# A change to a kernel

A Trainium2 kernel in raw Bass. Each change is traced through the code before it is run; then its result is given, and at the end why.

## The inputs

From the reference program:

~~~python
kernel_name = 'mk_decoder_preln_d1_seqx_r8_5a46d4'
~~~

The reference program's inputs, by name, type and shape:

~~~text
x: float32 [32, 128, 128]
ctx_1024: float32 [32, 128, 128]
L0_attn_W_attn: float32 [384, 128]
L0_attn_b_attn: float32 [384]
L0_attn_W_proj: float32 [128, 128]
L0_attn_b_proj: float32 [128]
L0_xattn_Wk: float32 [128, 128]
L0_xattn_Wv: float32 [128, 128]
L0_xattn_bv: float32 [128]
L0_xattn_Wq: float32 [128, 128]
L0_xattn_bq: float32 [128]
L0_xattn_Wo: float32 [128, 128]
L0_xattn_bo: float32 [128]
L0_ffn_router_w: float32 [8, 128]
L0_ffn_w_gate: float32 [8, 128, 256]
L0_ffn_w_up: float32 [8, 128, 256]
L0_ffn_w_down: float32 [8, 256, 128]
L0_ffn_sw_gate: float32 [128, 256]
L0_ffn_sw_up: float32 [128, 256]
L0_ffn_sw_down: float32 [256, 128]
L0_ffn_gate_w: float32 [1, 128]
~~~

## The kernel

This version passes the check below. Parts that the changes do not touch are left out, as marked.

~~~python
from contextlib import ExitStack
import concourse.bass as bass
from concourse import mybir
fp32 = mybir.dt.float32
fp32r = mybir.dt.float32r
bf16 = mybir.dt.bfloat16
u32 = mybir.dt.uint32
ALU = mybir.AluOpType
ACT = mybir.ActivationFunctionType
AX = mybir.AxisListType
B = 32
T = 128
C = 128
NH = 16
# ... lines 15 to 17 left out
HJ = 4
NJ = NH // HJ
HR = 3 * HD
KR = HJ * HR
VW = 32
VH = VW // 2
VP = 3 * VH
E = 8
FF = 256
NE = E + 1
FT = FF // 128
# ... lines 29 to 35 left out
SPARE = E - 1
XROWS = E * REG + SPARE * T
TRASH = 2 * B * T
RW = 132
# ... lines 40 to 42 left out
ORDER = {
# ... lines 44 to 49 left out
    "POOL": [
        ("scatter", -3, 0, None),
        ("weights", -24, None, None),
# ... lines 53 to 55 left out
    ],
    "PE": [
        ("scores", -3, None, None),
        ("turn_ffn", -10, None, None),
        ("xscores", -8, None, None),
        ("turn_y", -6, None, None),
        ("values", -5, None, None),
        ("xout", -9, None, None),
        ("turn_x2", -7, None, None),
        ("scores_t", -4, None, None),
        ("router", -10, None, None),
        ("attn_out", -6, None, None),
        ("project_v", -1, None, None),
# ... lines 69 to 75 stand in the diff
        ("turn_max", -3, None, None),
        ("turn_xprobs", -8, None, None),
    ],
    "ACT": [
        ("xscores", -9, None, None),
        ("turn_x2", -8, None, None),
        ("rstd_ffn", -10, None, None),
        ("exps", -5, 0, None),
        ("exps", -5, 1, None),
        ("project_v", -2, None, None),
        ("exps", -5, 2, None),
        ("exps", -5, 3, None),
        ("turn_x", 0, None, 0),
        ("rstd_x", 3, None, 0),
        ("turn_max", -4, None, None),
        ("xproject", -8, None, None),
# ... lines 92 to 98 stand in the diff
        ("turn_y", -6, None, None),
        ("copy", -3, 3, None),
        ("values", -5, None, None),
    ],
    "DVE": [
        ("split", -37, None, None),
        ("row_max", 0, 1, None),
        ("xscores", -5, None, None),
        ("xout", -6, None, None),
        ("row_max", 0, 2, None),
        ("row_max", 0, 3, None),
        ("turn_xprobs", -5, None, None),
        ("router", -7, None, None),
        ("attn_out", -3, None, None),
        ("tall_sums", -2, None, None),
        ("norm_x_stats", 8, None, 0),
        ("turn_x", 1, None, 0),
# ... lines 116 to 129 stand in the diff
END_SLOT = B - min(ahead for name, ahead, _, _ in ENTRIES if name not in LATE)
def timeline(engine):
    for s in range(FIRST_SLOT, END_SLOT):
        for name, ahead, part, which in ORDER[engine]:
            b = s + ahead
            if 0 <= b < LATE.get(name, B) and (which is None or b % GB == which):
                yield (name, b // GB if name in GROUP_STAGES else b) + (() if part is None else (part,))
SCORE_BANKS = 4
SLOT = [(0, 0, 512), (1, 0, 512), (2, 0, 512), (3, 0, 512)]
ROUTE_CONSTS = 4 + 2 * E + 4
CONSTS = 15
FIRST_CONSTS = 4
STORES = 2
W_LOADS = 15
BANK = {"turn_xprobs": 1, "turn_x": 0, "turn_y": 0, "xproject": 3, "attn_out": 3, "values": 1, "xscores": 3, "turn_ffn": 2, "xout": 2, "turn_max": 2, "project_v": 0, "tall_sums": 1, "router": 2, "turn_x2": 0, "ranks": 0, "project": (2, 0)}
# ... lines 145 to 154 left out
FILL, FILLS = bank_fills()
# ... lines 156 to 159 left out
def score_bank(item, j):
    return (NJ * BURST[item] + j) % SCORE_BANKS
def build(nc, x, ctx_in, W_attn, b_attn, W_proj, b_proj, Wk, Wv, bv, Wq, bq, Wo, bo, router_w,
          w_gate, w_up, w_down, sw_gate, sw_up, sw_down, gate_w, rope, lo_sign, out):
    ctx = ExitStack()
    with ctx:
        def sb(name, shape, dt=fp32):
            return ctx.enter_context(nc.sbuf_tensor(name, shape, dt))
        def sem(name):
            return ctx.enter_context(nc.semaphore(name))
# ... lines 170 to 186 left out
        vst = sb("vst", [T, GB * NH * VW])
# ... lines 188 to 222 left out
        rank = sb("rank", [T, GB, E])
# ... lines 224 to 232 left out
        tab = sb("tab", [T, 4, E])
        tabrow = sb("tabrow", [1, 2, 128], u32)
        padpos = sb("padpos", [T, E], u32)
        ident = sb("ident", [128, 128])
# ... lines 237 to 245 left out
        rope4 = sb("rope4", [HD // 2, 2, T])
        rope_rows = sb("rope_rows", [HD // 2, 128])
        one_row = sb("one_row", [1, 128])
        wqk = sb("wqk", [C, 2, C])
        wvT = sb("wvT", [C, C]); wpT = sb("wpT", [C, C]); woT = sb("woT", [C, C])
        wrT = sb("wrT", [C, NE])
        wA = sb("wA", [C, C])
        wM = sb("wM", [C, C])
        bqA = sb("bqA", [C, 1])
        bias1 = sb("bias1", [T, C])
        bias2 = sb("bias2", [T, C])
        wd = sb("wd", [128, NE, FT, C])
        flat = probs[:].rearrange("p r h t -> p (r h t)")
        raw = flat[:, 0:12 * C].rearrange("p (k c) -> p k c", c=C)
# ... lines 260 to 266 stand in the diff
        ramps = sb("ramps", [T, 32], u32)
        wgs_raw = flat[:, 3072:3072 + 2 * FF]
        ramp32 = sb("ramp32", [T, 32])
        ypair = x3T[:].rearrange("p (b c) -> p b c", b=B)
        wgu_raw = [m[:, 0:4 * 2 * FF].rearrange("p (e f) -> p e f", e=4) for m in (vst[:], flat)]
        xload = sb("xload", [T, XL, RW])
        xload_i = xload[:].bitcast(u32)
        padrow = sb("padrow", [T, E + SPARE, RW])
        padrow_i = padrow[:].bitcast(u32)
        xe_hi = xe[:, 0]
        xe_lo = xe[:, 1]
        yload = wide[:, 0:B * 2 * C].bitcast(fp32).rearrange("p (b r) -> p b r", b=B)
        vflat = vst[:]
        xsilu = vflat[:, 0:768].rearrange("p (n f) -> p n f", n=3)
        xh = vflat[:, 768:1536].rearrange("p (n f) -> p n f", n=3)
        xhT = flat[:, 3 * FT * 512:3 * FT * 512 + 768].rearrange("p (n f) -> p n f", n=3)
        ybuf = ctx_t
        cmp32 = vflat[:, 1536:1536 + E * 32].rearrange("p (e k) -> p e k", e=E)
        xs = nc.dram_tensor("xs", (XROWS, RW), fp32).ap()
        ys = nc.dram_tensor("ys", (TRASH + (E + SPARE) * T, C), fp32).ap()
        SC = [ctx.enter_context(nc.psum_tensor(f"ps_scores{i}", [T, 512], fp32)) for i in range(SCORE_BANKS)]
        PS, PT = SC[0:2], SC[2:4]
        PM = [ctx.enter_context(nc.psum_tensor(f"ps_shared{i}", [T, 512], fp32)) for i in range(8 - SCORE_BANKS)] + SC[4:]
        x_in = [sem("x_in0"), sem("x_in1")]
        w_in = sem("w_in"); wd_in = sem("wd_in"); wgu_in = [sem("wgu_in0"), sem("wgu_in1")]
        ctx_loaded = [sem(f"ctx_loaded{i}") for i in range(4)]
        out_written = sem("out_written")
        filled = [sem(f"bank_filled{i}") for i in range(len(SLOT))]
        drained = [sem(f"bank_drained{i}") for i in range(len(SLOT))]
        set_filled = [sem(f"set_filled{i}") for i in range(4)]; set_drained = [sem(f"set_drained{i}") for i in range(4)]
        const_ready = sem("const_ready"); arranged = sem("arranged"); pool_step = sem("pool_step"); setup_done = sem("setup_done")
        dve_step = sem("dve_step"); heads_cleared = sem("heads_cleared"); ones_set = sem("ones_set"); act_step = sem("act_step")
        x_stats = sem("x_stats"); x_rstd = sem("x_rstd"); x_centred = sem("x_centred"); x_normed = sem("x_normed")
        x_part = sem("x_part"); x_ln = sem("x_ln");
# ... lines 301 to 313 left out
        tables = sem("tables"); table_ready = sem("table_ready"); pad_ready = sem("pad_ready")
        tabled = sem("tabled"); route_step = sem("route_step"); consts_cast = sem("consts_cast"); wgs_in = sem("wgs_in")
        wgs_split = sem("wgs_split"); wgu_hi_done = sem("wgu_hi_done"); wgu_split = sem("wgu_split")
# ... lines 317 to 326 left out
        class Waits:
# ... lines 328 to 330 left out
            def ge(self, s, n):
                if n > self.passed.get(s, 0):
                    self.engine.wait_ge(s, n)
                    self.passed[s] = n
            def bank_free(self, item):
# ... lines 336 to 339 left out
                self.ge(drained[slot], n)
                return PM[bank][:, first:first + width]
            def bank_filled(self, item):
# ... lines 343 to 345 left out
                return PM[bank][:, first:first + width], drained[slot]
            def bank_read(self, item):
# ... lines 348 to 350 left out
                self.ge(drained[bank], n + 1)
            def scores_free(self, item):
                for j in reversed(range(NJ)):
                    last = NJ * BURST[item] + j - SCORE_BANKS
                    if last >= 0:
                        (name, b), k = BURSTS[last // NJ], last % NJ
                        if name == "scores_t":
                            self.ge(exped, NJ * b + k + 1)
                        elif k < 2:
                            self.ge(maxed, NJ * b + k + 1)
                        else:
                            self.ge(copied, 2 * b + k - 1)
                return [SC[score_bank(item, j)] for j in range(NJ)]
# ... lines 364 to 369 left out
        def _(sp):
# ... lines 371 to 394 left out
            def project(g, n):
# ... lines 396 to 398 left out
                w.ge(scored_t, NJ * GB * (g - 1))
# ... lines 400 to 402 left out
            def turn_max(b):
                w.bank_read(("turn_max", b))
                w.ge(scored_t, NJ * (b - 1))
# ... lines 406 to 412 left out
            sp.wait_ge(pad_ready, 2)
            for j in range(SPARE):
                sp.dma_start(xs[E * REG + j * T:E * REG + (j + 1) * T, :], padrow[:, E + j, :]).then_inc(pad_in, 16)
            sp.wait_ge(pad_in, 16 * SPARE)
            sp.wait_ge(tables, 1)
            for e in range(E):
                row = sp.value_load(padpos[0:1, e:e + 1], min_val=0, max_val=XROWS - T)
                sp.dma_start(xs[bass.ds(row, T), :], padrow[:, e, :]).then_inc(padded, 16)
# ... lines 421 to 424 left out
            sp.wait_ge(table_ready, 1)
            for i in range(TILES):
                if i >= XL:
                    sp.wait_ge(y_written[(i - XL) % 4], 16 * ((i - XL) // 4 + 1))
                row = sp.value_load(tabrow[0:1, 1, i:i + 1], min_val=0, max_val=XROWS - T)
# ... lines 430 to 442 left out
        def _(pool):
# ... lines 444 to 449 left out
            def norm_x_rows(g):
# ... lines 451 to 455 left out
                pool.tensor_tensor(xn1[:], xn1[:], rs1[:].rearrange("p (u a) -> p u a", a=1).broadcast_to([T, GB, C]), ALU.mult)\
# ... lines 457 to 462 left out
            def diagonal(m):
                const(pool.memset(m[:], 0.0))
                const(pool.affine_select(out=m[:], in_=m[:], compare_op=ALU.not_equal, fill=1.0, base=0,
                                         pattern=[[-1, 128]], channel_multiplier=1))
            diagonal(ident)
# ... lines 468 to 472 left out
            for j in range(4):
                r = slice(32 * j, 32 * (j + 1))
                const(pool.affine_select(out=causal[r, 0], in_=causal[r, 0], compare_op=ALU.is_ge, fill=MASKED, base=0,
                                         pattern=[[32, 4], [-1, T]], channel_multiplier=1))
                const(pool.affine_select(out=causal[r, 1], in_=causal[r, 1], compare_op=ALU.is_ge, fill=HIDDEN, base=0,
                                         pattern=[[-32, 4], [1, T]], channel_multiplier=-1))
# ... lines 479 to 486 left out
            const(pool.affine_select(out=tri16[:], in_=tri16[:], compare_op=ALU.is_gt, fill=0.0, base=0,
                                     pattern=[[1, 128]], channel_multiplier=-1))
# ... lines 489 to 494 left out
            const(pool.iota(rowid[:], pattern=[[1, 2], [2 * T, GB]], base=0, channel_multiplier=2))
            const(pool.iota(ids[:], pattern=[[0, 1]], base=0, channel_multiplier=1))
            pool.iota(ramps[:], pattern=[[128, 32]], base=0, channel_multiplier=0).then_inc(const_ready, 1)
            def norm_x(g):
                if g > 0:
                    norm_x_rows(g)
                part = res[:, g * GB:(g + 1) * GB, :]
                w.ge(x_normed, g + 1)
                if g == 0:
                    pool.wait_ge(setup_done, 1)
                pool.tensor_tensor(part, part, bias1[:].rearrange("p (a c) -> p a c", a=1).broadcast_to([T, GB, C]), ALU.add)\
                    .then_inc(xbias_added, 1)
            def scatter(b, k):
                g, u = b // GB, b % GB
                w.ge(routed, g + 1)
                pool.indirect_dma_start(out=xs, out_offset=bass.IndirectOffsetOnAxis(ap=posu[:, g % 2, k, u:u + 1], axis=0),
                                        in_=xrow[:, g % 2, k, u, :], in_offset=None).then_inc(scattered[g % 2][u], 16)
            def attn_out(b):
                w.bank_read(("attn_out", b))
# ... lines 514 to 523 stand in the diff
                pool.wait_ge(xe_y, i + 1)
                pool.indirect_dma_start(out=ys, out_offset=bass.IndirectOffsetOnAxis(ap=xload_i[:, i % XL, C + 1:C + 2], axis=0),
                                        in_=ybuf[:, i % 4, :], in_offset=None).then_inc(y_written[i % 4], 16)
            for g in range(NG):
                pool.wait_ge(y_loaded[g], 16)
                pool.wait_ge(xb_split, g + 1)
                pool.tensor_tensor(ypair[:, g * GB:(g + 1) * GB, :], yload[:, g * GB:(g + 1) * GB, 0:C],
                                   yload[:, g * GB:(g + 1) * GB, C:2 * C], ALU.add).then_inc(y_paired, 1)
        @block.tensor
        def _(pe):
            w = Waits(pe)
            pe.wait_ge(const_ready, FIRST_CONSTS)
            pe.wait_ge(w_in, 16 * W_LOADS)
            for k in range(3):
                pe.transpose(PM[0][:, k * C:(k + 1) * C], wa[:, k, :], ident[:])
            pe.transpose(PM[0][:, 3 * C:4 * C], wsq[:, 0, :], ident[:]).then_inc(set_filled[0], 1)
            pe.transpose(PM[1][:, 0:C], wsq[:, 4, :], ident[:])
            pe.transpose(PM[1][:, C:C + NE], wr[:], ident[0:NE, 0:NE])
            pe.wait_ge(arranged, 2)
            for k in range(2):
                mm = pe.matmul(PM[1][:, 2 * C + k:2 * C + k + 1], brow[:, k, :], one_row[:, 0:1], start=True, stop=True)
            mm.then_inc(set_filled[1], 1)
            pe.matmul(PM[2][:, 0:C], wsq[:, 3, :], wsq[:, 1, :], start=True, stop=True)
            pe.matmul(PM[2][:, C:C + 1], wsq[:, 1, :], cols[:, 2:3], start=True, stop=True)
            pe.matmul(PM[2][:, 2 * C:4 * C], rope_rows[:], rope4[:].rearrange("p k t -> p (k t)"), start=True, stop=True).then_inc(set_filled[2], 1)
# ... lines 549 to 551 left out
            pe.matmul(PM[3][:, 0:C], wsq[:, 2, :], woT[:], start=True, stop=True)
            pe.matmul(PM[3][:, C:2 * C], bcol[:, 0, :], wpT[:], start=True, stop=False)
            pe.matmul(PM[3][:, C:2 * C], one_row[:], rows[:, 0, :], start=False, stop=True)
            pe.matmul(PM[3][:, 2 * C:3 * C], bcol[:, 1, :], woT[:], start=True, stop=False)
            pe.matmul(PM[3][:, 2 * C:3 * C], one_row[:], rows[:, 1, :], start=False, stop=True).then_inc(set_filled[3], 1)
            def turn_x(g):
                bank = w.bank_free(("turn_x", g))
                w.ge(x_normed, g + 1)
                for u in range(GB):
                    mm = pe.transpose(bank[:, u * T:(u + 1) * T], xn1[:, u, :], ident[:])
                mm.then_inc(put_bank(("turn_x", g)), 1)
# ... lines 563 to 575 left out
            def scores(b):
# ... lines 577 to 580 left out
                for j in range(NJ):
# ... lines 582 to 585 left out
                for j in range(NJ):
                    r = slice(32 * j, 32 * (j + 1))
                    for a in range(4):
                        keys = T - 32 * a
                        mm = pe.matmul(bank[j][32 * a:32 * (a + 1), :].rearrange("p (i t) -> p i t", i=HJ)[:, :, 32 * a:], ident16[r, r],
                                       causal[r, 0, a, 32 * a:].rearrange("p (i t) -> p i t", i=1).broadcast_to([32, HJ, keys]),
                                       start=False, stop=True, skip_group_check=True)
                    mm.then_inc(scored, 1)
            def turn_max(b):
                bank = w.bank_free(("turn_max", b))
                w.ge(maxed, NJ * (b + 1))
                pe.transpose(bank[0:NH, 0:T], negmax[:, b % 2, :], ident[:]).then_inc(put_bank(("turn_max", b)), 1)
            def scores_t(b):
# ... lines 599 to 603 left out
                for j in range(NJ):
                    pe.matmul(bank[j][:], one_row4[32 * j:32 * j + 1, :], max_row[32 * j:32 * j + 1, b % 2, :], start=True, stop=False)
                pe.wait_ge(q_placed[g % 2], 16 * HJ * (g // 2 + 1))
                for j in range(NJ):
                    r = slice(32 * j, 32 * (j + 1))
                    pe.matmul(bank[j][:], qk[r, g % 2, 1, ts], q_heads[r, g % 2, :, ts], start=False, stop=True)
                for j in range(NJ):
                    r = slice(32 * j, 32 * (j + 1))
                    for a in range(4):
                        last = 32 * (a + 1)
                        mm = pe.matmul(bank[j][32 * a:last, :].rearrange("p (i t) -> p i t", i=HJ)[:, :, 0:last], ident16[r, r],
                                       causal[r, 1, a, 0:last].rearrange("p (i t) -> p i t", i=1).broadcast_to([32, HJ, last]),
                                       start=False, stop=True, skip_group_check=True)
                    mm.then_inc(scored_t, 1)
            def values(b):
                bank = w.bank_free(("values", b))
                w.ge(exped, NJ * (b + 1))
                w.bank_read(("project_v", b))
                for r in range(2):
                    for half in range(2):
                        for i in range(4):
                            pair = half * 4 + i
                            mm = pe.matmul(bank[VW * i:VW * (i + 1), half * T:(half + 1) * T],
                                           v_pairs[:, b % 4, pair, r * VH:r * VH + VW], probs[:, b % 2, 2 * pair + r, :],
                                           start=(r == 0 and half == 0), stop=(r == 1 and half == 1), skip_group_check=True)
                mm.then_inc(put_bank(("values", b)), 1)
            def tall_sums(b):
                bank = w.bank_free(("tall_sums", b))
                w.bank_read(("values", b))
                for half in range(2):
                    mm = pe.transpose(bank[:, half * T:(half + 1) * T], yu[:, half * T:(half + 1) * T], ident[:])
                mm.then_inc(put_bank(("tall_sums", b)), 1)
            def turn_y(b):
                bank = w.bank_free(("turn_y", b))
                w.bank_read(("tall_sums", b))
                pe.transpose(bank[:, 0:T], yn[:], ident[:]).then_inc(put_bank(("turn_y", b)), 1)
# ... lines 640 to 643 left out
            def turn_x2(b):
# ... lines 645 to 647 left out
                pe.transpose(bank[:, 0:T], xn2[:], ident[:])
                pe.transpose(bank[:, T:2 * T], ctx_t[:, b % 4, :], ident[:])\
# ... lines 650 to 661 left out
            def turn_xprobs(b):
                bank = w.bank_free(("turn_xprobs", b))
                w.bank_read(("xscores", b))
                pe.transpose(bank[:, 0:T], xprobs[:], ident[:]).then_inc(put_bank(("turn_xprobs", b)), 1)
            def xout(b):
                bank = w.bank_free(("xout", b))
                w.bank_read(("turn_xprobs", b))
                pe.matmul(bank[:, 0:C], xprobsT[:], cm[:, b % 2, :], start=True, stop=True)\
                    .then_inc(put_bank(("xout", b)), 1)
            def turn_ffn(b):
                bank = w.bank_free(("turn_ffn", b))
                w.ge(xn3_ready, b + 1)
                pe.transpose(bank[:, 0:T], xrow[:, (b // GB) % 2, 0, b % GB, 0:C], ident[:]).then_inc(put_bank(("turn_ffn", b)), 1)
            def router(b):
                bank = w.bank_free(("router", b))
                w.bank_read(("turn_ffn", b))
                pe.matmul(bank[:, 0:NE], x3T[:, b * T:(b + 1) * T], wrT[:], start=True, stop=True).then_inc(put_bank(("router", b)), 1)
            def ranks(g):
                bank = w.bank_free(("ranks", g))
# ... lines 681 to 684 left out
                pe.matmul(bank[:, GB * E:GB * E + E], ones16[:], nxt, start=True, stop=True).then_inc(put_bank(("ranks", g)), 1)
            def gate_up(g):
                k = g % 2
                pe.wait_ge(xb_split, g + 1)
                if g == 0:
                    pe.wait_ge(wgs_split, 1)
                    pe.wait_ge(maxed, NJ * B)
                    pe.wait_ge(copied, 2 * B)
                    pe.wait_ge(exped, NJ * B)
                if g == AHEAD:
                    pe.wait_ge(xe_h, TILES)
                    pe.wait_ge(xe_split, TILES)
                for f in range(FT):
                    w.ge(h_ready, FT * (g - 1) + f + 1)
                    for dst, col, done in ((PS[f], f * 128, gate_done), (PT[f], FF + f * 128, up_done)):
                        for r, (a, m) in enumerate(((wgs_hi, xT_hi), (wgs_hi, xT_lo), (wgs_lo, xT_hi))):
                            mm = pe.matmul(dst[:], a[:, col:col + 128], m[:, k, :], start=(r == 0), stop=(r == 2))
                        mm.then_inc(done, 1)
            def down(g):
                pe.wait_ge(h_ready, FT * (g + 1))
                if g == 0:
                    pe.wait_ge(wd_in, 16 * NE)
                    for k in range(len(SLOT)):
                        pe.wait_ge(drained[k], FILLS[k])
                w.ge(mixed, g - 1)
                if g == AHEAD:
                    pe.wait_ge(xe_y, TILES)
                for f in range(FT):
                    for t in range(GB):
                        mm = pe.matmul(PM[g % 2][:, t * C:(t + 1) * C], h_all[:, g % 2, f, t * T:(t + 1) * T],
                                       wd[:, E, f, :], start=(f == 0 and t == 0), stop=(f == FT - 1 and t == GB - 1),
                                       skip_group_check=True)
                mm.then_inc(down_done, 1)
# ... lines 718 to 731 stand in the diff
                w.ge(xe_split, i - 1)
                if i < 2:
                    pe.wait_ge(h_ready, FT * AHEAD)
                pe.transpose(PT[i % 2][:, 0:T], xload[:, i % XL, 0:C], ident[:]).then_inc(xe_turned, 1)
            def gates(i, e):
                w.ge(xe_split, i + 1)
                w.ge(xe_h, i - 1)
                if i == 0:
                    pe.wait_ge(wgu_split, E)
                for r, (a, m) in enumerate(((xe_hi, wgu_hi), (xe_hi, wgu_lo), (xe_lo, wgu_hi))):
                    mm = pe.matmul(PS[i % 2][:], a[:, i % 4, :], m[:, bass.ds(e, 1), :].rearrange("p a f -> p (a f)"),
                                   start=(r == 0), stop=(r == 2))
                mm.then_inc(xe_gated, 1)
            def turn_h(i):
                w.ge(xe_h, i + 1)
                w.ge(xe_hT, i - 1)
                for f in range(FT):
                    mm = pe.transpose(PM[2 + i % 2][:, f * 128:(f + 1) * 128], xh[:, i % 3, f * 128:(f + 1) * 128], ident[:])
                mm.then_inc(xe_h_turned, 1)
            def downs(i, e):
# ... lines 752 to 755 left out
                for f in range(FT):
                    mm = pe.matmul(PM[i % 2][:, 0:C], xhT[:, i % 3, f * 128:(f + 1) * 128],
                                   wd[:, bass.ds(e, 1), f, :].rearrange("p a c -> p (a c)"), start=(f == 0), stop=(f == FT - 1))
                mm.then_inc(xe_downed, 1)
            pe.wait_ge(table_ready, 1)
            expert = {}
            regs = [[pe.alloc_register(f"expert{p}{k}") for k in range(4)] for p in range(2)]
            def load_experts(i):
                quad = regs[i // 4 % 2]
                pe.reg_load(quad, tabrow[0:1, 0, i:i + 4])
# ... lines 766 to 779 left out
            for g in range(AHEAD, NG):
                gate_up(g)
# ... lines 782 to 785 left out
        def _(act):
# ... lines 787 to 815 left out
            def copy(b, j):
                w.ge(scored, NJ * b + j + 1)
                w.ge(maxed, NJ * (b - 1) + j + 1)
                act.activation(s_copy[:, j - 2, :], SC[score_bank(("scores", b), j)][:], ACT.Copy).then_inc(copied, 1)
            def exps(b, j):
                w.ge(scored_t, NJ * b + j + 1)
# ... lines 822 to 840 left out
            def xproject(b):
                bank, drain = w.bank_filled(("xproject", b))
                w.bank_read(("xout", b - 2))
                act.activation(qa[:], bank[:, 0:T], ACT.Identity, bias=bqA[:, 0:1])
                act.activation(cm[:, b % 2, :], bank[:, T:2 * T], ACT.Copy).then_inc(drain, 1)
            def xscores(b):
                bank, drain = w.bank_filled(("xscores", b))
                w.ge(xneg_ready, b + 1)
                w.bank_read(("turn_xprobs", b - 1))
                w.ge(x_inverse, b - 1)
                act.activation(xprobs[:], bank[:, 0:T], ACT.Exp, bias=xneg[:, 0:1], accum_out=xsum[:, b % 2, :]).then_inc(drain, 1)
            def turn_xprobs(b):
                bank, drain = w.bank_filled(("turn_xprobs", b))
                w.bank_read(("xout", b - 1))
# ... lines 855 to 863 left out
            def route(g):
                act.wait_ge(centred, g + 1)
                act.activation(mx9[:], mx9[:], ACT.Exp).then_inc(route_exped, 1)
            def split(g):
                w.ge(up_done, FT * (g - 1))
                act.activation(xT_hi[:, g % 2, :], x3T[:, g * GB * T:(g + 1) * GB * T], ACT.Copy).then_inc(xb_hi_done, 1)
            def silus(g):
                for f in range(FT):
                    act.wait_ge(gate_done, FT * g + f + 1)
                    w.ge(h_ready, FT * (g - 1) + f + 1)
                    act.activation(silu[:, f, :], PS[f][:], ACT.Silu).then_inc(silu_done, 1)
            def weights(n):
                for e in (2 * n, 2 * n + 1):
                    act.wait_ge(wgu_in[e // 4], 16 * 2 * 4)
                    act.wait_ge(scored_t, NJ * B)
                    act.activation(wgu_hi[:, e, :], wgu_raw[e // 4][:, e % 4, :], ACT.Copy).then_inc(wgu_hi_done, 1)
# ... lines 880 to 886 stand in the diff
                    split(g + 2)
            def round_x(i):
                act.wait_ge(xe_turned, i + 1)
                w.ge(xe_gated, i - 3)
                act.activation(xe_hi[:, i % 4, :], PT[i % 2][:, 0:T], ACT.Copy).then_inc(xe_hi_done, 1)
            def gated(i):
                act.wait_ge(xe_gated, i + 1)
                w.ge(xe_h, i - 2)
                act.activation(xsilu[:, i % 3, :], PS[i % 2][:, 0:FF], ACT.Silu).then_inc(xe_silu, 1)
            def keep_y(i):
                act.wait_ge(xe_downed, i + 1)
                w.ge(y_written[i % 4], 16 * (i // 4))
                act.activation(ybuf[:, i % 4, :], PM[i % 2][:, 0:C], ACT.Copy).then_inc(xe_y, 1)
# ... lines 900 to 906 left out
            for g in range(AHEAD, NG):
                if g + 1 < NG:
                    split(g + 1)
                silus(g)
        @block.vector
        def _(dve):
# ... lines 913 to 937 left out
            dve.tensor_copy(brow[:].rearrange("a k (r d i) -> a k r d i", r=NJ, i=HJ),
                            rows[:, 2:4, :].rearrange("a k (r i d) -> a k r d i", r=NJ, i=HJ)).then_inc(arranged, 1)
            dve.wait_ge(const_ready, FIRST_CONSTS)
            dve.tensor_copy(rope_rows[:].rearrange("p (n d i) -> p n d i", n=2 * NJ, i=HJ),
                            ident[0:HD // 2, 0:HD // 2].rearrange("p (n d i) -> p n d i", n=1, i=1)
                            .broadcast_to([HD // 2, 2 * NJ, HD // 2, HJ])).then_inc(arranged, 1)
            clear(k_heads[:, 0])
            dve.wait_ge(set_filled[1], 1)
            dve.tensor_copy(woT[:], PM[1][:, 0:C])
            dve.tensor_copy(bqk[:], PM[1][:, 2 * C:2 * C + 2])
            dve.tensor_copy(wrT[:], PM[1][:, C:C + NE]).then_inc(set_drained[1], 1)
            dve.wait_ge(set_filled[0], 1)
            for k in range(2):
                dve.tensor_copy(wqk[:, k, :].rearrange("p (r d i) -> p r d i", r=NJ, i=HJ),
                                PM[0][:, k * C:(k + 1) * C].rearrange("p (r i d) -> p r d i", r=NJ, i=HJ))
            dve.tensor_copy(wvT[:], PM[0][:, 2 * C:3 * C])
            dve.tensor_copy(wpT[:], PM[0][:, 3 * C:4 * C]).then_inc(set_drained[0], 1)
            dve.wait_ge(set_filled[2], 1)
            dve.tensor_scalar(wA[:], PM[2][:, 0:C], XSCALE, None, ALU.mult)
            dve.tensor_copy(ropes[:].rearrange("p k t -> p (k t)"), PM[2][:, 2 * C:4 * C])
            dve.tensor_scalar(bqA[:], PM[2][:, C:C + 1], XSCALE, None, ALU.mult).then_inc(set_drained[2], 1)
            dve.wait_ge(set_filled[3], 1)
            dve.tensor_copy(wM[:], PM[3][:, 0:C])
            dve.tensor_copy(bias1[:], PM[3][:, C:2 * C])
            dve.tensor_copy(bias2[:], PM[3][:, 2 * C:3 * C]).then_inc(set_drained[3], 1)
            dve.wait_ge(set_drained[3], 1)
            dve.memset(rsum[:], 0.0).then_inc(setup_done, 1)
            def late_setup():
                dve.wait_ge(const_ready, CONSTS + STORES + ROUTE_CONSTS)
                dve.tensor_copy(kcol[:], ids[:])
                dve.tensor_copy(ramp32[:], ramps[:]).then_inc(consts_cast, 1)
                dve.wait_ge(wgs_in, 32)
                step(dve.tensor_copy(wgs_hi[:], wgs_raw))
                dve.tensor_tensor(wgs_lo[:], wgs_raw, wgs_hi[:].bitcast(fp32), ALU.subtract).then_inc(wgs_split, 1)
            def norm_x_stats(g):
                if g > 0:
                    group_stats(g)
            def project(g, n):
                bank, drain = w.bank_filled(("project", g, n))
                col = 1 - n
                w.ge(scored_t, NJ * GB * (g - 1))
                dve.scalar_tensor_tensor(out=qk[:, g % 2, col, :].rearrange("p (u t) -> p u t", u=GB),
                                         in0=bank[:].rearrange("p (u t) -> p u t", u=GB), scalar=bqk[:, col:col + 1],
                                         in1=ropes[:, col, :].rearrange("p (a t) -> p a t", a=1).broadcast_to([128, GB, T]),
                                         op0=ALU.add, op1=ALU.mult).then_inc(drain, 1)
# ... lines 983 to 988 left out
            def row_max(b, j):
                if j < 2:
                    w.ge(scored, NJ * b + j + 1)
# ... lines 992 to 997 left out
                dve.reduce_max(negmax[:, b % 2, j * HJ:(j + 1) * HJ], part.rearrange("p (i t) -> p i t", i=HJ),
                               axis=AX.X, negate=True).then_inc(maxed, 1)
            def tall_sums(b):
# ... lines 1001 to 1005 left out
                dve.tensor_tensor(yn[:].rearrange("p (h d) -> p h d", d=HD), heads[:, :, 0:HD],
                                  ysum[:].rearrange("p (h a) -> p h a", a=1).broadcast_to([T, NH, HD]), ALU.mult)\
# ... lines 1008 to 1010 left out
            def attn_out(b):
# ... lines 1012 to 1015 left out
                dve.tensor_tensor(x1[:, b % 4, :], bank[:, 0:C], one(b), ALU.add).then_inc(drain, 1)
# ... lines 1017 to 1021 left out
            def norm_xattn(b):
                w.ge(x1_rstd, b + 1)
                w.bank_read(("turn_x2", b - 1))
                dve.tensor_scalar(xn2[:], x1[:, b % 4, :], mv2[:, 0:1], rs2[:, 0:1], ALU.subtract, ALU.mult)\
                    .then_inc(xn2_ready, 1)
            def norm_ffn(b):
# ... lines 1028 to 1030 left out
                dve.tensor_scalar(xrow[:, g % 2, 0, u, 0:C], res[:, b, :], mv3[:, 0:1], rs3[:, 0:1], ALU.subtract, ALU.mult)\
                    .then_inc(xn3_ready, 1)
            def xscores(b):
                bank, _ = w.bank_filled(("xscores", b))
                w.bank_read(("xscores", b - 1))
                dve.reduce_max(xneg[:], bank[:, 0:T], axis=AX.X, negate=True).then_inc(xneg_ready, 1)
            def turn_xprobs(b):
                w.bank_read(("xscores", b))
                dve.reciprocal(xinv[:], xsum[:, b % 2, :]).then_inc(x_inverse, 1)
            def xout(b):
                bank, drain = w.bank_filled(("xout", b))
                w.ge(x_inverse, b + 1)
                w.ge(x1b_ready, b + 1)
                dve.scalar_tensor_tensor(out=one(b), in0=bank[:, 0:C], scalar=xinv[:, 0:1], in1=x1b[:, b % 4, :],
                                         op0=ALU.mult, op1=ALU.add).then_inc(drain, 1)
                w.bank_read(("xout", b))
# ... lines 1047 to 1050 left out
            def router(b):
                g, u = b // GB, b % GB
                bank, drain = w.bank_filled(("router", b))
# ... lines 1054 to 1058 left out
            def rstep(ins):
                ahead[0] += 1
                ins.then_inc(route_step, 1)
                dve.wait_ge(route_step, ahead[0])
            def route(g):
                p = g % 2
                w.bank_read(("router", GB * (g + 1) - 1))
                m8, i8 = mx8[:, p], ix8[:, p]
                dve.tensor_scalar(mx9[:, :, E:NE], glog[:, g * GB:(g + 1) * GB].rearrange("p (u a) -> p u a", a=1), -1.0, None, ALU.mult)
                dve.tensor_tensor(mx9[:, :, 0:E], m8, m8[:, :, 0:1].broadcast_to([T, GB, E]), ALU.subtract).then_inc(centred, 1)
                for k in range(2):
                    ins = dve.tensor_tensor(sel[:, k], iota8[:].rearrange("p (a e) -> p a e", a=1).broadcast_to([T, GB, E]),
                                            i8[:, :, k:k + 1].broadcast_to([T, GB, E]), ALU.is_equal)
                rstep(ins)
                rstep(dve.tensor_tensor(selb[:], sel[:, 0], sel[:, 1], ALU.add))
                for u in range(GB):
                    nxt = cum[:, p, u + 1, :] if u + 1 < GB else cum[:, 1 - p, 0, :]
                    ins = dve.tensor_tensor(nxt, cum[:, p, u, :], selb[:, u, :], ALU.add)
                    if u + 1 < GB:
                        rstep(ins)
# ... lines 1079 to 1082 left out
                dve.tensor_scalar(xrow_i[:, p, :, :, C + 1], rowid[:], float(2 * T * GB * g), None, ALU.add)
                dve.wait_ge(route_exped, g + 1)
                dve.tensor_scalar(cwg[:, g * GB:(g + 1) * GB].rearrange("p (u a) -> p u a", a=1), mx9[:, :, E:NE], 1.0, None, ALU.add)
                rstep(dve.reduce_sum(rsum[:], mx9[:, :, 0:E], axis=AX.X))
                rstep(dve.reciprocal(rinv[:], rsum[:]))
                rstep(dve.reciprocal(cwg[:, g * GB:(g + 1) * GB], cwg[:, g * GB:(g + 1) * GB]))
                for k in range(2):
                    dve.tensor_tensor(xrow[:, p, k, :, C:C + 1], mx9[:, :, k:k + 1], rinv[:].rearrange("p (u a) -> p u a", a=1), ALU.mult)
            def ranks(g):
                p = g % 2
                bank, drain = w.bank_filled(("ranks", g))
                if g == NG - 1:
                    dve.tensor_copy(tab[:, 0, :], bank[:, GB * E:GB * E + E])
                rstep(dve.tensor_tensor(rank[:], bank[:, 0:GB * E].rearrange("p (u e) -> p u e", u=GB),
                                        eoff[:].rearrange("p (a e) -> p a e", a=1).broadcast_to([T, GB, E]), ALU.add))
                for k in range(2):
                    ins = dve.tensor_tensor(sel[:, k], sel[:, k], rank[:], ALU.mult)
                rstep(ins)
                rstep(dve.reduce_sum(posf[:], sel[:], axis=AX.X))
                dve.wait_ge(route_step, ahead[0])
                dve.tensor_copy(posu[:, p], posf[:]).then_inc(drain, 1)
                w.bank_read(("ranks", g))
                dve.memset(rsum[:], 0.0).then_inc(routed, 1)
                if g == NG - 1:
                    ends()
            def ends():
                rstep(dve.tensor_tensor(rank[:, 0, :], tab[:, 0, :], eoff[:], ALU.add))
                dve.tensor_scalar(padpos[:], rank[:, 0, :], kcol[:, 0:1], None, ALU.add).then_inc(tables, 1)
            def table():
                cnt, end, ek, off = (tab[:, k, :] for k in range(4))
                rstep(dve.tensor_tensor(cmp32,
                                        cnt.rearrange("p (e a) -> p e a", a=1).broadcast_to([T, E, 32]),
                                        ramp32[:].rearrange("p (a k) -> p a k", a=1).broadcast_to([T, E, 32]), ALU.is_gt))
                rstep(dve.reduce_sum(cnt, cmp32, axis=AX.X))
                rstep(dve.tensor_copy(end[:, 0:1], cnt[:, 0:1]))
                for e in range(1, E):
                    rstep(dve.tensor_tensor(end[:, e:e + 1], end[:, e - 1:e], cnt[:, e:e + 1], ALU.add))
                rstep(dve.tensor_scalar(rank[:, 0, :], end, kcol[:, 0:1], None, ALU.is_le))
                rstep(dve.tensor_tensor(rank[:, 1, :], rank[:, 0, :], cnt, ALU.mult))
                dve.reduce_sum(ek[:, 0:1], rank[:, 0, :], axis=AX.X)
                rstep(dve.reduce_sum(off[:, 0:1], rank[:, 1, :], axis=AX.X))
                rstep(dve.tensor_tensor(off[:, 0:1], kcol[:], off[:, 0:1], ALU.subtract))
                rstep(dve.tensor_scalar(off[:, 0:1], off[:, 0:1], float(T), None, ALU.mult))
                rstep(dve.scalar_tensor_tensor(out=off[:, 0:1], in0=ek[:, 0:1], scalar=float(REG), in1=off[:, 0:1],
                                               op0=ALU.mult, op1=ALU.add))
                dve.tensor_scalar(ek[:, 0:1], ek[:, 0:1], float(E - 1), None, ALU.min).then_inc(tables, 1)
            def split(g):
                dve.wait_ge(xb_hi_done, g + 1)
                w.ge(up_done, FT * (g - 1))
                dve.tensor_tensor(xT_lo[:, g % 2, :], x3T[:, g * GB * T:(g + 1) * GB * T], xT_hi[:, g % 2, :].bitcast(fp32), ALU.subtract)\
                    .then_inc(xb_split, 1)
            def hidden(g):
                for f in range(FT):
                    dve.wait_ge(silu_done, FT * g + f + 1)
                    dve.wait_ge(up_done, FT * g + f + 1)
                    w.ge(down_done, g - 1)
                    dve.tensor_tensor(h_all[:, g % 2, f, :], silu[:, f, :], PT[f][:], ALU.mult).then_inc(h_ready, 1)
            def mix(g):
                dve.wait_ge(down_done, g + 1)
                for t in range(GB):
                    part = res[:, g * GB + t, :]
                    ins = dve.scalar_tensor_tensor(out=part, in0=PM[g % 2][:, t * C:(t + 1) * C], scalar=cwg[:, g * GB + t:g * GB + t + 1],
                                                   in1=part, op0=ALU.mult, op1=ALU.add)
                ins.then_inc(mixed, 1)
            def weights(n):
                for e in (2 * n, 2 * n + 1):
                    dve.wait_ge(wgu_hi_done, e + 1)
# ... lines 1150 to 1166 stand in the diff
                dve.tensor_tensor(xe_lo[:, i % 4, :], PT[i % 2][:, 0:T], xe_hi[:, i % 4, :].bitcast(fp32), ALU.subtract).then_inc(xe_split, 1)
            def hidden_x(i):
                dve.wait_ge(xe_silu, i + 1)
                w.ge(xe_h_turned, i - 2)
                dve.scalar_tensor_tensor(out=xh[:, i % 3, :], in0=xsilu[:, i % 3, :], scalar=xload[:, i % XL, C:C + 1],
                                         in1=PS[i % 2][:, FF:2 * FF], op0=ALU.mult, op1=ALU.mult).then_inc(xe_h, 1)
            def keep_hT(i):
                dve.wait_ge(xe_h_turned, i + 1)
                w.ge(xe_downed, i - 2)
                dve.tensor_copy(xhT[:, i % 3, :], PM[2 + i % 2][:, 0:FF]).then_inc(xe_hT, 1)
            for s in range(TILES + 3):
                if s < TILES:
                    rest(s)
# ... lines 1180 to 1183 left out
            def add_y(g):
                dve.wait_ge(y_paired, g + 1)
                part = res[:, g * GB:(g + 1) * GB, :]
                dve.tensor_tensor(part, part, ypair[:, g * GB:(g + 1) * GB, :], ALU.add).then_inc(y_both, 1)
            for g in range(AHEAD, NG):
                if g + 1 < NG:
                    split(g + 1)
# ... lines 1191 to 1203 left out
def lo_signs():
    import numpy as np
    term = np.arange(KR) // HD % 3
    return -np.stack([term == 2, term == 1], axis=1).astype(np.float32)
def rotary_factors():
# ... lines 1209 to 1213 left out
    return np.stack([f * np.float32(QSCALE), f], axis=1).astype(np.float32)
# ... lines 1215 to 1227 left out
~~~

## The check

Each version is built for the chip and then run in the instruction-level simulator with its race detector on. The run must end, and the outputs must be finite and agree with the reference within bounds. A version can fail by a data race, a semaphore race, a deadlock, NaN or inf, wrong values, a read of memory that it has not written, or a refusal by the build. The simulator fills memory that was never written with NaN and refuses most reads of bytes that still belong to an earlier tile.

## Change 1, to the kernel above

~~~diff
--- before.py
+++ after.py
@@ -69,7 +69,6 @@
         ("tall_sums", -5, None, None),
         ("project", 0, 0, 0),
         ("ranks", -14, None, 0),
-        ("gate_up", -42, None, None),
         ("xproject", -7, None, None),
         ("project", 0, 1, 0),
         ("turn_x", 1, None, 0),
@@ -92,7 +91,6 @@
         ("split", -31, None, None),
         ("rstd_xattn", -7, None, None),
         ("route", -14, None, 0),
-        ("weights", -42, None, None),
         ("turn_xprobs", -9, None, None),
         ("copy", -3, 2, None),
         ("turn_ffn", -10, None, None),
@@ -116,14 +114,13 @@
         ("norm_ffn", -6, None, None),
         ("route", -10, None, 0),
         ("ranks", -11, None, 0),
-        ("weights", -39, None, None),
         ("project", 3, 0, 0),
         ("project", 3, 1, 0),
         ("norm_xattn", -3, None, None),
         ("row_max", 1, 0, None),
     ],
 }
-LATE = {"weights": NJ, "split": 2, "gate_up": 1}
+LATE = {"weights": 1, "split": 2}
 GROUP_STAGES = ("norm_x_stats", "rstd_x", "norm_x", "turn_x", "project", "route", "ranks")
 ENTRIES = [entry for entries in ORDER.values() for entry in entries]
 FIRST_SLOT = -max(ahead for _, ahead, _, _ in ENTRIES)
@@ -260,7 +257,7 @@
         wa = raw[:, 0:3, :]
         wsq = raw[:, 3:8, :]
         bcol = raw[:, 8:10, :]
-        h_all = flat[:, 0:2 * FT * 512].rearrange("p (r f t) -> p r f t", r=2, f=FT)
+        h_all = sb("h_all", [128, 2, FT, 512])
         silu = flat[:, 2 * FT * 512:3 * FT * 512].rearrange("p (f t) -> p f t", f=FT)
         kcol = sb("kcol", [T, 1])
         ids = sb("ids", [T, 1], u32)
@@ -514,10 +511,9 @@
                 w.bank_read(("xout", b - 4))
                 pool.tensor_tensor(x1b[:, b % 4, :], x1[:, b % 4, :], bias2[:], ALU.add).then_inc(x1b_ready, 1)
             def weights(n):
-                if n == 0:
-                    pool.memset(padrow[:], 0.0).then_inc(pad_ready, 1)
-                    pool.wait_ge(pad_ready, 1)
-                    pool.iota(padrow_i[:, :, C + 1], pattern=[[T, E + SPARE]], base=TRASH, channel_multiplier=1).then_inc(pad_ready, 1)
+                pool.memset(padrow[:], 0.0).then_inc(pad_ready, 1)
+                pool.wait_ge(pad_ready, 1)
+                pool.iota(padrow_i[:, :, C + 1], pattern=[[T, E + SPARE]], base=TRASH, channel_multiplier=1).then_inc(pad_ready, 1)
             w.run("POOL", {"norm_x": norm_x,
                    "attn_out": attn_out, "scatter": scatter, "weights": weights})
             for i in range(TILES):
@@ -718,14 +714,16 @@
             w.run("PE", dict(turn_x=turn_x, project=project, project_v=project_v, scores=scores, turn_max=turn_max, scores_t=scores_t,
                        values=values, tall_sums=tall_sums, turn_y=turn_y, attn_out=attn_out, turn_x2=turn_x2,
                        xproject=xproject, xscores=xscores, turn_xprobs=turn_xprobs, xout=xout, turn_ffn=turn_ffn,
-                       router=router, ranks=ranks, gate_up=gate_up))
+                       router=router, ranks=ranks))
+            gate_up(0)
+            pe.wait_ge(tables, 2)
+            w.ge(drained[2], FILLS[2])
+            for k in range(2):
+                mm = pe.matmul(PM[2][0:1, k * 128:(k + 1) * 128], tab[:, 2 + k, 0:1], ident[:], start=True, stop=True)
+            mm.then_inc(tabled, 1)
             for g in range(1, AHEAD):
                 gate_up(g)
                 down(g - 1)
-            pe.wait_ge(tables, 2)
-            for k in range(2):
-                mm = pe.matmul(PM[2][0:1, k * 128:(k + 1) * 128], tab[:, 2 + k, 0:1], ident[:], start=True, stop=True)
-            mm.then_inc(tabled, 1)
             down(AHEAD - 1)
             def turn(i):
                 pe.wait_ge(xloaded[i % XL], 16 * (i // XL + 1))
@@ -880,7 +878,9 @@
             w.run("ACT", dict(turn_max=turn_max, copy=copy, rstd_x=rstd_x, turn_x=turn_x, project_v=project_v, exps=exps,
                        values=values, turn_y=turn_y, rstd_xattn=rstd_xattn, turn_x2=turn_x2,
                        xproject=xproject, xscores=xscores, turn_xprobs=turn_xprobs, rstd_ffn=rstd_ffn, turn_ffn=turn_ffn,
-                       route=route, weights=weights, split=split))
+                       route=route, split=split))
+            for n in range(E // 2):
+                weights(n)
             for g in range(AHEAD):
                 silus(g)
                 if g + 2 <= AHEAD:
@@ -1150,17 +1150,18 @@
                     dve.tensor_tensor(wgu_lo[:, e, :], wgu_raw[e // 4][:, e % 4, :], wgu_hi[:, e, :].bitcast(fp32), ALU.subtract)\
                         .then_inc(wgu_split, 1)
             w.run("DVE", dict(norm_x_stats=norm_x_stats, turn_x=turn_x, project=project, row_max=row_max, tall_sums=tall_sums, attn_out=attn_out, norm_xattn=norm_xattn, norm_ffn=norm_ffn, xscores=xscores,
-                       turn_xprobs=turn_xprobs, xout=xout, router=router, route=route, ranks=ranks, weights=weights, split=split))
-            dve.wait_ge(wgu_split, E)
+                       turn_xprobs=turn_xprobs, xout=xout, router=router, route=route, ranks=ranks, split=split))
+            table()
             hidden(0)
-            table()
+            dve.wait_ge(tabled, 1)
+            dve.tensor_copy(tabrow[:].rearrange("p k t -> p (k t)"), PM[2][0:1, 0:2 * 128]).then_inc(table_ready, 1)
+            for n in range(E // 2):
+                weights(n)
             for g in range(1, AHEAD):
                 if g + 1 <= AHEAD:
                     split(g + 1)
                 hidden(g)
                 mix(g - 1)
-            dve.wait_ge(tabled, 1)
-            dve.tensor_copy(tabrow[:].rearrange("p k t -> p (k t)"), PM[2][0:1, 0:2 * 128]).then_inc(table_ready, 1)
             mix(AHEAD - 1)
             def rest(i):
                 dve.wait_ge(xe_hi_done, i + 1)
~~~

### Trace

1. The diff, hunk by hunk.
 - PE order: `gate_up` at -42 leaves the timeline.
 - ACT order: `weights` at -42 leaves.
 - DVE order: `weights` at -39 leaves. `LATE` becomes `{"weights": 1, "split": 2}`.
 - `h_all`: formerly `flat[:, 0:2048]`, now its own `[128, 2, FT, 512]` fp32 tensor.
 - POOL `weights`: the `if n == 0` guard goes. It touches `padrow` and `pad_ready`.
 - PE tail: `gate_up(0)` after the run, then the table matmuls into `PM[2]` behind `drained[2]`, then the loop over g.
 - ACT tail: `weights(0..3)` before `silus`.
 - DVE tail: `table()`, `hidden(0)`, copy to `tabrow`, `weights(0..3)`, then the loop. The `wait_ge(wgu_split, E)` is gone.

2. Timeline. `ORDER["POOL"]` keeps `("weights", -24)`. With limit 1 it yields only b = 0 (s = 24), so the memset and the iota run once. `pad_ready` reaches 1, Pool waits for 1, and the iota takes it to 2, which meets `sp.wait_ge(pad_ready, 2)`. The limit of 4 with the guard gave the same two increments. `END_SLOT` skips names in `LATE`; `gate_up` and `weights` never set it. `ranks` at -14 puts it at 46 or more, so DVE `split` at -37 still runs at s = 37 and 38. This place closes.

3. Space and legality of `h_all`. The new tensor needs 2*2*512*4 = 8192 bytes per partition. The other allocations are partly left out, so no total can be formed. As operands, DVE writes it in `hidden` and PE reads it in `down` after `h_ready` reaches FT*(g+1). Every element read has been written: `hidden(g)` fills both f for slot g % 2. Slot 0 is rewritten by `hidden(2)` after `w.ge(down_done, 1)`. This closes apart from the unseen total.

4. Deadlock at the new tails?
 - PE `gate_up(0)` needs `xb_split` 1 (DVE split 0, in the run), `wgs_split` 1 and the final counts of `maxed`, `copied` and `exped`. Its `h_ready` targets are -1 and 0, which cost nothing.
 - ACT `weights` needs `wgu_in[0]` and `wgu_in[1]` at 128 and `scored_t` at 128, none of which comes from the DVE tail in the printed code. `silus(0)` then needs `gate_done` 1 and 2, from `gate_up(0)`.
 - DVE `table()` waits only on its own `route_step`. `hidden(0)` needs `silu_done` and `up_done`.
 - PE waits for `tables` 2 (one from `ends`, one from `table`) and for the bank-2 drains, both earlier on DVE or ACT. DVE then waits for `tabled`.
 - DVE `weights` waits for `wgu_hi_done` 1..8, which ACT has already given. PE `gates(0)` waits for `wgu_split` 8.
 No cycle shows in the printed lines.

5. `PM[2]`. Its last timeline reader is covered by `w.ge(drained[2], FILLS[2])`. The matmuls at columns 0:128 and 128:256 raise `tabled`, and DVE copies after that. `turn_h(0)`, the next writer of `PM[2]`, sits behind `xe_h`, which DVE raises after the copy. `tabrow` is read after `table_ready`. This closes.

6. What shares memory with the raw expert weights? `wgu_raw = [m[:, 0:4 * 2 * FF] ... for m in (vst[:], flat)]`. One expert is 512 floats, so `wgu_raw[0]` is `vst[0:2048]`: e = 0 at 0:512, e = 1 at 512:1024, e = 2 at 1024:1536, e = 3 at 1536:2048. `wgu_raw[1]` is `flat[0:2048]`, where `h_all` used to be. With `h_all` moved out, `hidden(0)` before DVE `weights(2)` no longer destroys experts 4 and 5. `silu` sits at `flat[2048:3072]`, outside the raw weights. The `flat` half closes.

7. The `vst` half. Users of `vst` through `vflat` are `xsilu` (0:768), `xh` (768:1536) and `cmp32 = vflat[:, 1536:1536 + E * 32]`, that is 1536:1792. `xsilu` and `xh` are written only after `xe_gated`, which follows `wgu_split` 8, so they are safe. `cmp32` is written by the first instruction of `table()`: `rstep(dve.tensor_tensor(cmp32, ..., ALU.is_gt))`. Its 256 floats are the first half of expert 3 in `wgu_raw[0]`.

8. Does anything place that write after the last reader of expert 3? Before the change, DVE ran `weights(1)` for e = 3 in the timeline and then waited `wgu_split` 8, with `table()` later. Those went together. Now `table()` is the first call after the run. Its waits are all `route_step`, preceded by the DVE run, which holds no `wgu_in`, `wgu_hi_done` or `wgu_split` wait in the printed lines.

9. The other side, ACT `weights(1)`, e = 3. It waits `wgu_in[0]` at 128 and `scored_t` at NJ*B = 128, then reads `wgu_raw[0][:, 3, :]`. Neither wait follows the `cmp32` write. DVE first waits on ACT work later than this read in `hidden(0)` (`silu_done` 1), which is after `table()`. ACT's last signals that DVE needs before `table()`, such as `route_exped`, come from the ACT run, before `weights`. The ACT read and the DVE write of `vst[1536:1792]` are therefore unordered in both directions. They are separate engines, which the Trainium skill's architecture overview describes as independent instruction streams synchronised only by semaphores.

10. The DMA filling `vst` is issued in left-out lines. Its exact gate does not matter: even if it has landed before `table()`, the ACT read still conflicts with the `cmp32` write. Were it later, the DMA write would conflict as well.

11. Consequence for values. DVE `weights(1)` later computes `wgu_raw[0][:, 3, :] - wgu_hi[:, 3, :]`. If the data had landed, half of the raw row now holds 0/1 compare results, so expert 3's low part is false by the size of the weights. If the DMA lands over `cmp32` before `reduce_sum`, the tile counts are false. Either is finite and wrong, but the conflicting access stands on every schedule.

12. Weighing. The timeline, `pad_ready`, `PM[2]` and the `flat` alias hold. The `cmp32` write over expert 3 of `wgu_raw[0]`, with no semaphore between DVE `table()` and ACT `weights(1)`, is certain by structure, and the race detector should meet it before outputs are compared. Wrong values rank second, and a space refusal for 8 KiB is a remote third. The forecast is a data race.

Verdict before the run: it fails with a data race (chance of passing: 4 in 100).

### Result

The version failed with a data race.

~~~text
RaceCondition: Single-core race (core 0)
WRITE(vst) without proper synchronization with prior op READ(vst) which is Activation instruction #685, but this WRITE is only synchronized with Activation instructions through #681.
Prior Instruction I-10229 : ACT Activation wait:S[scored_t]>=128 out=[dt.float32r@wide_set+1536:[[8192, 128], [1, 512]]] in=[dt.float32@vst_set+1536:[[2048, 128], [1, 512]], 0, 1, 0] func=ActivationFunctionType.Copy  update:S[wgu_hi_done]++1
Current Instruction I-12815 : DVE TensorTensor out=[dt.float32@vst_set+1536:[[2048, 128], [1, 256]]] in=[dt.float32@tab_set:[[32, 128], [1, 8], [0, 32]], dt.float32@ramp32_set:[[32, 128], [0, 8], [1, 32]]] op=AluOpType.is_gt  update:S[route_step]++1
~~~

## Trying a fix

Steps 7 to 9 found this: the message's WRITE of vst+1536, 256 floats, is `cmp32`; its READ, I-10229, is ACT `weights(1)` at e = 3. Columns 3840:4096 of `flat` are outside every printed tail view, so `cmp32` can lie there and `table()` stay early.

~~~diff
--- before.py
+++ after.py
@@ -279,5 +279,5 @@
         xhT = flat[:, 3 * FT * 512:3 * FT * 512 + 768].rearrange("p (n f) -> p n f", n=3)
         ybuf = ctx_t
-        cmp32 = vflat[:, 1536:1536 + E * 32].rearrange("p (e k) -> p e k", e=E)
+        cmp32 = flat[:, 3 * FT * 512 + 768:3 * FT * 512 + 768 + E * 32].rearrange("p (e k) -> p e k", e=E)
         xs = nc.dram_tensor("xs", (XROWS, RW), fp32).ap()
         ys = nc.dram_tensor("ys", (TRASH + (E + SPARE) * T, C), fp32).ap()
~~~

`cmp32` ends at 4096, the width that the indexing of `probs` implies, after `xhT` at 3072:3840. Its last earlier users, ACT `exps` and PE `values(31)`, precede PE `ranks(NG - 1)`, whose bank DVE awaits before `table()`. No space is added and `vst` keeps expert 3 whole. The remaining risks are a left-out user of those columns and a second race hidden behind the first, perhaps around the earlier `table_ready`; both look small. Chance of passing: 85 in 100.

The patched version passed the check.

The run bears out the cure: with `cmp32` in `flat[3840:4096]` the check passes, and both `h_all` and the early `table()` stay. No wait is added and nothing of the change is given up. The pass also answers, for the simulator, the forecast's worries about a left-out user of those columns and a second race. It proves nothing for a chip, where the patched version was not run. The printed code shows no other place to mend.

## Why change 1 failed

The rule is the message's: a write must be ordered after an earlier read of the same bytes by another engine. In the passing kernel DVE's own `weights(1)` waited for `wgu_hi_done` 4, and `dve.wait_ge(wgu_split, E)` stood ahead of `table()`. A semaphore after ACT's read would not suffice, because DVE's later subtraction also reads `wgu_raw[0][:, 3, :]`.

A chip would be harmed (not run): the Trainium skill's architecture page says that engines run in parallel and synchronise only through semaphores. By program order the subtraction follows the overwrite, so where the raw weights have landed before `table()` it reads compare results in their place.

The trace in hindsight. The forecast was right, by the real cause. Steps 7 to 9 decided it. The message adds the direction, with the ACT read as the prior operation, where step 9 had said that neither order was enforced. Recounted, the 8192 bytes of `h_all`, the `wgu_in` target 128 and the `h_ready` targets -1 and 0 hold. Step 3's missing space total and step 10's DMA gate rested on left-out lines; the runs settle that the build accepts the added tensor. The pass of the patched version also bears out step 4, that the new tails do not hang, and shows no further fault behind the race. Step 10 went too far in saying that the gate does not matter: a load of `vst` held back until `table()` had last read `cmp32` would have ordered ACT's read, through `wgu_in`, after that use. Step 9's order in that direction rested on the same left-out gate; the message, with the read as the prior operation, shows that no such gate was there. Step 11's wrong values were never reached. Its size for them is loose: with ACT's copy made from the true weights, each element of the low part would be off by the compare result, 0 or 1, less the weight.

To carry over. When a block is moved ahead of waits that used to precede it, list every SBUF view it reads or writes, reduce each to its base tensor and element range, and look for accesses to those elements, on its own engine, on others and by DMA, that the dropped waits used to put before it and that conflict with it, a write being on at least one side.
